# A change to a kernel

A Trainium2 kernel in raw Bass. Each change is traced through the code before it is run; then its result is given, and at the end why.

## The inputs

From the reference program:

~~~python
kernel_name = 'mk_xattn_seq_d4_seqx_r4_8806d8'
~~~

The reference program's inputs, by name, type and shape:

~~~text
x: float32 [8, 256, 320]
ctx_768: float32 [8, 120, 192]
L0_xattn_ln1_g: float32 [320]
L0_xattn_ln1_b: float32 [320]
L0_xattn_ln2_g: float32 [320]
L0_xattn_ln2_b: float32 [320]
L0_xattn_ln3_g: float32 [320]
L0_xattn_ln3_b: float32 [320]
L0_xattn_Wq1: float32 [320, 320]
L0_xattn_Wk1: float32 [320, 320]
L0_xattn_Wv1: float32 [320, 320]
L0_xattn_Wo1: float32 [320, 320]
L0_xattn_bo1: float32 [320]
L0_xattn_Wq2: float32 [320, 320]
L0_xattn_Wk2: float32 [192, 320]
L0_xattn_Wv2: float32 [192, 320]
L0_xattn_Wo2: float32 [320, 320]
L0_xattn_bo2: float32 [320]
L0_xattn_Wff1: float32 [320, 2560]
L0_xattn_bff1: float32 [2560]
L0_xattn_Wff2: float32 [1280, 320]
L0_xattn_bff2: float32 [320]
L1_xattn_n1_g: float32 [320]
L1_xattn_n1_b: float32 [320]
L1_xattn_q1: float32 [320, 320]
L1_xattn_k1: float32 [320, 320]
L1_xattn_v1: float32 [320, 320]
L1_xattn_o1_w: float32 [320, 320]
L1_xattn_o1_b: float32 [320]
L1_xattn_n2_g: float32 [320]
L1_xattn_n2_b: float32 [320]
L1_xattn_q2: float32 [320, 320]
L1_xattn_k2: float32 [192, 320]
L1_xattn_v2: float32 [192, 320]
L1_xattn_o2_w: float32 [320, 320]
L1_xattn_o2_b: float32 [320]
L1_xattn_n3_g: float32 [320]
L1_xattn_n3_b: float32 [320]
L1_xattn_ff_w1: float32 [320, 2560]
L1_xattn_ff_b1: float32 [2560]
L1_xattn_ff_w2: float32 [1280, 320]
L1_xattn_ff_b2: float32 [320]
L2_xattn_Wq: float32 [320, 320]
L2_xattn_Wk: float32 [192, 320]
L2_xattn_Wv: float32 [192, 320]
L2_xattn_Wk_ip: float32 [192, 320]
L2_xattn_Wv_ip: float32 [192, 320]
L2_xattn_Wo: float32 [320, 320]
L2_xattn_bo: float32 [320]
L3_xattn_Wq: float32 [320, 320]
L3_xattn_Wk: float32 [192, 320]
L3_xattn_Wv: float32 [192, 320]
L3_xattn_Wq_ca: float32 [4, 320]
L3_xattn_Wk_ca: float32 [192, 320]
L3_xattn_Wv_ca: float32 [192, 320]
L3_xattn_Wout: float32 [320, 320]
L3_xattn_b_out: float32 [320]
~~~

## The kernel

This version passes the check below. Parts that the changes do not touch are left out, as marked.

~~~python
from contextlib import ExitStack
import numpy as np
import concourse.bass as bass
from concourse import mybir
F32 = mybir.dt.float32
BF16 = mybir.dt.bfloat16
ACT = mybir.ActivationFunctionType
ALU = mybir.AluOpType
AX = mybir.AxisListType
RMAX = bass.bass_isa.ReduceOp.max
B, N, C, CTX, M = 8, 256, 320, 192, 120
HALVES = N // 128
CKS = [107, 107, 106]
XKS = [96, 96]
FF = 4 * C
FT = FF // 128
# ... lines 17 to 22 stand in the diff
    def __init__(self, heads, dh, pitch, per_tile, bw, block=None):
        self.h, self.dh, self.pitch, self.ht, self.bw = heads, dh, pitch, per_tile, bw
        self.nt = -(-heads // per_tile)
        self.rows = pitch * per_tile
        self.block = block or bw
        self.ot = heads * bw // 128
        self.per_bank = 2 * 128 // bw
        self.banks = -(-heads // self.per_bank)
        self.pairs = heads // 2
HQ = Heads(20, 16, 25, 5, 32)
# ... lines 33 to 35 left out
def rows(x, i, t):
    return x[:, bass.ds(i * (HALVES * C) + t * C, C)]
class Event:
    def __init__(self, sem, per, first=0):
        self.sem, self.per, self.first = sem, per, first
    def at(self, i, k):
        return self.sem, i * self.per + (k + self.first)
class Ring:
    def __init__(self, phase, name, tile, units, slots, tail=None):
        self.tile, self.units = tile, units
        self.tail = slots if tail is None else tail
        self.shift = 0 if tail is None else 1
        self.skipped = [len(range(u, self.tail, units)) * self.shift for u in range(units)]
        per = [len(range(u, slots, units)) for u in range(units)]
        self.fill = [phase.event(f"{name}_filled_{u}", per[u]) for u in range(units)]
        self.empty = [phase.event(f"{name}_read_{u}", per[u], first=1) for u in range(units)]
    def __getitem__(self, n):
        return self.tile[:, n % self.units]
    def filled(self, n):
        return self.fill[n % self.units].sem, 1
    def read(self, n):
        return self.empty[n % self.units].sem, 1
# ... lines 58 to 61 left out
    def filled_at(self, i, n):
        return self.count(self.fill, i, n, 1)
    def free_at(self, i, n):
        return self.count(self.empty, i, n, 0)
    def read_at(self, i, n):
        return self.count(self.empty, i, n, 1)
class Phase:
    def __init__(self, nc, name, G):
        self.nc, self.name, self.G, self.ctx = nc, name, G, ExitStack()
        self.loads, self.sems, self.started = [], [], []
# ... lines 72 to 81 left out
    def sb(self, name, shape, dt=F32):
        return self.ctx.enter_context(self.nc.sbuf_tensor(f"{self.name}_{name}", shape, dt))
    def event(self, name, per, first=0):
        self.sems.append(self.ctx.enter_context(self.nc.semaphore(f"{self.name}_{name}")))
        if first:
            self.started.append(self.sems[-1])
        return Event(self.sems[-1], per, first)
    def weight(self, name, dt=F32):
        src = self.G.dram[name]
# ... lines 91 to 98 stand in the diff
            sp.sem_inc(sem, 1)
        for t, src in self.loads:
            sp.dma_start(t[:], src).then_inc(self.loaded.sem, 16)
    def wait_loads(self, eng):
        eng.wait_ge(self.loaded.sem, 16 * len(self.loads))
class Norm:
    def __init__(self, P, slot, gb):
        self.P, self.slot, self.gb = P, slot, gb
        if gb is None:
            self.xnT = P.sb("xnT", [CKS[0], 3, N])
            self.xn = P.sb("xn", [128, HALVES, C])
            self.xn_ready = P.event("xn_ready", HALVES)
            return
        self.xnT = P.sb("xnT", [CKS[0], 3, N])
        self.stats = P.sb("stats", [128, HALVES, 6])
        self.waited = P.sb("waited", [128, HALVES])
        self.mv = P.sb("mv", [128, HALVES, 2])
        self.var = P.sb("var", [128, HALVES])
        self.rstd = P.sb("rstd", [128, HALVES])
        self.xn = P.sb("xn", [128, HALVES, C])
        self.stats_ready = P.event("stats_ready", HALVES)
        self.mv_ready = P.event("mv_ready", HALVES)
        self.var_ready = P.event("var_ready", 1)
        self.rstd_ready = P.event("rstd_ready", 1)
        self.xn_ready = P.event("xn_ready", HALVES)
# ... lines 124 to 150 left out
    def tensor(self, pe, i):
        P, u = self.P, self.P.ring[self.slot]
        pe.wait_ge(*P.ring.free_at(i, self.slot))
        for t in range(HALVES):
            pe.wait_ge(*self.xn_ready.at(i, t + 1))
            for k, ck in enumerate(CKS):
                last = P.nc.tensor.transpose(u[0:ck, k * N + t * 128:k * N + (t + 1) * 128],
                                             self.xn[:, t, sum(CKS[:k]):sum(CKS[:k + 1])], P.G.ident[:, :])
        last.then_inc(*P.ring.filled(self.slot))
    def vector_T(self, v, i):
        P, u = self.P, self.P.ring[self.slot]
# ... lines 162 to 171 left out
    def __init__(self, P):
        self.P = P
        self.now = P.sb("ctx_now", [XKS[0], 2, M])
        self.ready = P.event("ctx_ready", 1)
# ... lines 176 to 189 left out
        last = nc.tensor.matmul(out[0:c1 - c0, 0:C], src[0:ck, k, c0:c1], w[0:ck, k, :],
                                start=k == 0, stop=k == len(ks) - 1)
# ... lines 192 to 195 left out
    def __init__(self, P, hd, segments):
        self.hd, self.segments = hd, segments
        self.mpad = P.sb("mpad", [128, HALVES, hd.nt * hd.ht, hd.pitch])
        self.bias = P.sb("bias", [128, HALVES, hd.h, segments])
        self.sums = P.sb("sums", [128, HALVES, hd.h, segments])
        self.inverse = P.sb("inverse", [128, HALVES, hd.h, segments])
        self.ipad = P.sb("ipad", [128, HALVES, hd.h * segments, hd.block])
        self.qaug = P.sb("qaug", [hd.rows, hd.nt, N])
        self.E = P.sb("E", [128, 2, 1024])
        self.iT = P.sb("iT", [128, hd.ot, N])
class Attention:
    def __init__(self, P, name, hd, segments, key_tiles, scale, slot, work):
        self.P, self.hd, self.segments, self.tiles, self.scale = P, hd, segments, key_tiles, scale
        self.keys, self.ns = segments[-1][1], len(segments)
        self.work = work
        self.order = self.plan()
        with_slot = [item for item in self.order if item[0] in "STER"]
        self.slot = {item: slot + n for n, item in enumerate(with_slot)}
        self.slots = len(with_slot)
        self.oTn = P.sb(name + "oTn", [128, hd.ot, N])
        self.kM = P.sb(name + "kM", [hd.rows, hd.h, 128 * len(key_tiles) if len(key_tiles) > 1 else key_tiles[0]])
        self.kM_ready = P.event(name + "kM_ready", hd.h)
        self.max_ready = P.event(name + "max_ready", hd.pairs)
        self.bias_ready = P.event(name + "bias_ready", hd.pairs)
        self.inverse_ready = P.event(name + "inverse_ready", hd.banks)
        self.ipad_ready = P.event(name + "ipad_ready", hd.banks)
        self.pv_done = P.event(name + "pv_done", hd.pairs)
        self.obank_read = P.event(name + "obank_read", hd.banks, first=1)
# ... lines 224 to 227 left out
    def plan(self):
        hd, order = self.hd, []
# ... lines 230 to 255 left out
        while inv < hd.banks:
            order.append(("I", inv))
# ... lines 258 to 264 stand in the diff
                continue
            slot = self.slot[kind, n]
            u = ring[slot]
            pe.wait_ge(*ring.free_at(i, slot))
            if kind == "S":
                if n == 0:
                    pe.wait_ge(*ring.read_at(i, q_slot))
# ... lines 272 to 302 left out
                                                   P.G.ident[:, :])
            last.then_inc(*ring.filled(slot))
# ... lines 305 to 312 stand in the diff
                    self.tensor_pv(pe, i, V, n, W.E)
    def tensor_pv(self, pe, i, V, p, weights):
        P, nc, hd = self.P, self.P.nc, self.hd
        g = 2 * p // hd.per_bank
        if 2 * p % hd.per_bank == 0:
            pe.wait_ge(*self.obank_read.at(i, max(g - 1, 0)))
        pe.wait_ge(*P.ring.read_at(i, self.slot["E", p]))
# ... lines 320 to 329 left out
    def scalar(self, act, i):
        P, nc, hd, ring, W = self.P, self.P.nc, self.hd, self.P.ring, self.work
        for kind, n in self.order:
            if kind == "S":
                slot = self.slot[kind, n]
                act.wait_ge(*self.bias_ready.at(i, n + 1))
                for a in range(2):
                    for t in range(HALVES):
                        for s, (k0, k1) in enumerate(self.segments):
                            c = a * 512 + t * N
                            part = ring[slot][:, c + k0:c + k1]
                            last = nc.scalar.activation(part, part, ACT.Exp, bias=W.bias[:, t, 2 * n + a, s:s + 1],
                                                        scale=self.scale,
# ... lines 343 to 362 left out
        P, nc, hd = self.P, self.P.nc, self.hd
# ... lines 364 to 371 left out
    def vector(self, v, i, qT, midway=None, before_last_bank=None):
        P, nc, hd, ring, W = self.P, self.P.nc, self.hd, self.P.ring, self.work
        for kind, n in self.order:
# ... lines 375 to 408 left out
            elif kind == "M":
                w = min(2, hd.ot - 2 * n)
                v.wait_ge(*ring.read_at(i, self.slot["R", n]))
                v.wait_ge(*self.pv_done.at(i, self.last_pair_of_bank(n) + 1))
                nc.vector.tensor_tensor(self.oTn[:, 2 * n:2 * n + w, :].rearrange("p a n -> p (a n)"),
                                        P.G.obanks[:, n % 2, 0:w * N],
# ... lines 415 to 446 stand in the diff
        gb, w1, b1 = P.weight(name + "_gb"), P.weight(name + "_w1"), P.weight(name + "_b1")
# ... lines 448 to 456 stand in the diff
        ring = P.ring
        with nc.Block() as block:
# ... lines 459 to 462 left out
            def _(g):
                norm.gpsimd(g, 0)
                with g.Fori(0, B) as i:
                    norm.gpsimd(g, i + 1)
            @block.tensor
# ... lines 468 to 473 stand in the diff
                        u = ring[slot]
                        pe.wait_ge(*ring.free_at(i, slot))
                        if m == 0:
                            pe.wait_ge(*ring.read_at(i, norm.slot))
                        for part in range(2):
                            for a in range(2):
                                c = (part * FT + 2 * m + a) * 128
                                for k, ck in enumerate(CKS):
                                    last = nc.tensor.matmul(u[:, part * 512 + a * N:part * 512 + (a + 1) * N],
                                                            w1[0:ck, k, c:c + 128], norm.xnT[0:ck, k, :],
# ... lines 484 to 490 stand in the diff
                with act.Fori(0, B) as i:
                    for m in range(pairs):
                        act.wait_ge(*ring.filled_at(i, m))
                        if m >= 2:
                            act.wait_ge(*ring.read_at(i, m - 2))
                        for a in range(2):
                            c = FT + 2 * m + a
                            last = nc.scalar.activation(g_sb[:, m % 2, a, :],
                                                        ring[m][:, 512 + a * N:512 + (a + 1) * N],
                                                        gelu, bias=b1[:, c:c + 1])
                        last.then_inc(gelu_ready.sem, 1)
            @block.vector
            def _(v):
# ... lines 504 to 509 stand in the diff
                        v.wait_ge(*gelu_ready.at(i, m + 1))
                        for a in range(2):
# ... lines 512 to 515 left out
                        last.then_inc(*ring.read(m))
                    norm.vector_T(v, i + 1)
                    out.vector(v, i)
def attention_phase(nc, G, name, hd, norm_first, own_kv, segments, scale):
    P = Phase(nc, name, G)
    with P:
        gb = P.weight(name + "_gb") if norm_first else None
        two = len(segments) == 2
        wq, wo, bo = P.weight(name + "_wq"), P.weight(name + "_wo"), P.weight(name + "_bo")
# ... lines 525 to 529 left out
        masks = P.weight(name + "_masks")
        tiles = [128, 128] if own_kv else [M]
        V = P.sb("V", [128, len(tiles), hd.h, hd.bw])
# ... lines 533 to 541 stand in the diff
        zeroed = P.event("zeroed", 2)
        ring = P.ring
        with nc.Block() as block:
# ... lines 545 to 548 left out
            def _(g):
                nc.gpsimd.memset(work.mpad[:, :, :, :], 0.0).then_inc(zeroed.sem, 1)
                nc.gpsimd.memset(V[:, :, :, :], 0.0).then_inc(zeroed.sem, 1)
# ... lines 552 to 560 left out
            def _(pe):
                def projections(i):
# ... lines 563 to 570 left out
                    last.then_inc(*ring.filled(K))
                    pe.wait_ge(*ring.free_at(i, Q))
                    pe.wait_ge(*ring.read_at(i, XT))
                    project_T(nc, ring[Q], hd, wq, norm.xnT, CKS, 0, N).then_inc(*ring.filled(Q))
                    pe.wait_ge(*ring.free_at(i, VS))
# ... lines 576 to 579 left out
                    else:
                        for s, w in enumerate(wv):
                            last = project_rows(nc, ring[VS][:, s * 512:], ctx_rows.now, XKS, w, 0, M)
                    last.then_inc(*ring.filled(VS))
# ... lines 584 to 592 stand in the diff
            def _(act):
                def copies(i):
                    act.wait_ge(*ring.filled_at(i, K))
                    nc.scalar.activation(kT[:, :, :], ring[K][0:hd.rows, :]
                                         .rearrange("p (j n) -> p j n", n=N)[:, 0:hd.nt, 0:att.keys],
                                         ACT.Copy).then_inc(*ring.read(K))
                    act.wait_ge(*ring.filled_at(i, Q))
                    nc.scalar.activation(qT[:, :, :], ring[Q][0:hd.rows, 0:hd.nt * N]
                                         .rearrange("p (j n) -> p j n", n=N), ACT.Copy).then_inc(*ring.read(Q))
# ... lines 602 to 606 left out
            def _(v):
                def keys_and_values(i):
# ... lines 609 to 611 left out
                    if own_kv:
                        nc.vector.tensor_copy(V[:, 0, :, 0:hd.dh], heads(0, 128))
                        nc.vector.tensor_copy(V[:, 1, :, 0:hd.dh], heads(1, 128)).then_inc(*ring.read(VS))
                    elif not two:
                        nc.vector.tensor_copy(V[0:M, 0, :, 0:hd.dh], heads(0, M)).then_inc(*ring.read(VS))
                    else:
                        for s in range(2):
                            b0 = s * hd.block
                            last = nc.vector.tensor_scalar(V[0:M, 0, :, b0:b0 + hd.dh], heads(s, M),
                                                           key_mask[0:M, s:s + 1], None, ALU.mult)
                        last.then_inc(*ring.read(VS))
                P.wait_loads(v)
                v.wait_ge(zeroed.sem, 2)
# ... lines 625 to 630 stand in the diff
                    out.vector(v, i)
AMAX, AMAX_ALL, DELTA, INVERSE = 0, 3, 6, 9
SCORE, NEG_SCORE, NEG_INV_SCORE = 12, 13, 14
WMAX, WMAX_ALL, W_DELTA, OUT_SCALE = 15, 16, 17, 18
Q_LEVELS, W_LEVELS = 127.0, 255.0
def quantised_stores(nc, ctx, G):
    sb = lambda name, shape: ctx.enter_context(nc.sbuf_tensor(name, shape, F32))
    G.q_all = sb("q_all", [HQ.rows, B * HQ.nt * N])
    G.k_all = sb("k_all", [HQ.rows, B * HQ.nt * N])
    G.v_all = sb("v_all", [128, B * HALVES * C])
    G.max_all = sb("max_all", [128, B * HALVES * HQ.h])
    G.sum_all = sb("sum_all", [128, B * HALVES * HQ.h])
    G.row_all = sb("row_all", [128, B * HALVES * HQ.h, 3])
    G.scalars = sb("scalars", [128, 20])
def project_phase(nc, G, name, own_kv):
    P = Phase(nc, name + "_project", G)
    hd = HQ
    keys = N if own_kv else M
    ks = CKS if own_kv else XKS
    kp = min(keys, 128)
    halves = keys // kp
# ... lines 652 to 658 stand in the diff
        zeroed = P.event("zeroed", 2)
        copied = P.event("copied", 3)
        now_ready = P.event("now_ready", 3)
        amax_ready = P.event("amax_ready", 1, first=1)
        maxima_shared = P.event("maxima_shared", 1)
        step = P.event("scalar_step", 1)
        ring, S = P.ring, G.scalars
        with nc.Block() as block:
# ... lines 667 to 720 left out
            def _(v):
# ... lines 722 to 724 left out
                with v.Fori(0, B) as i:
# ... lines 726 to 733 left out
                    for slot in (Q, K, VS):
                        v.wait_ge(*ring.read_at(i, slot))
# ... lines 736 to 738 left out
                nc.vector.tensor_scalar(S[:, DELTA:DELTA + 3], S[:, AMAX_ALL:AMAX_ALL + 3], 1e-8, 1.0 / Q_LEVELS,
                                        ALU.max, ALU.mult).then_inc(step.sem, 1)
                v.wait_ge(step.sem, 1)
                nc.vector.reciprocal(S[:, INVERSE:INVERSE + 3], S[:, DELTA:DELTA + 3]).then_inc(step.sem, 1)
                nc.vector.scalar_tensor_tensor(out=S[:, SCORE:SCORE + 1], in0=S[:, DELTA:DELTA + 1],
                                               scalar=hd.dh ** -0.5, in1=S[:, DELTA + 1:DELTA + 2],
                                               op0=ALU.mult, op1=ALU.mult).then_inc(step.sem, 1)
                v.wait_ge(step.sem, 3)
                nc.vector.tensor_scalar(S[:, NEG_SCORE:NEG_SCORE + 1], S[:, SCORE:SCORE + 1], -1.0, None,
# ... lines 748 to 754 stand in the diff
        self.P, self.keys, self.masks, self.with_v = P, keys, masks, with_v
        self.kp = min(keys, 128)
        self.halves = keys // self.kp
        self.tq = P.sb("tq", [hd.rows, hd.nt, N])
        self.tk = P.sb("tk", [hd.rows, hd.nt, keys])
        self.q = P.sb("q_int", [hd.rows, hd.nt, N], BF16)
        self.k = P.sb("k_int", [hd.rows, hd.nt, keys], BF16)
        self.kM = P.sb("kM", [hd.rows, hd.h, keys], BF16)
        self.rounded = P.event("rounded", 2 + with_v)
        self.k_ready = P.event("k_ready", 1)
        self.q_ready = P.event("q_ready", hd.nt)
        self.kM_ready = P.event("kM_ready", hd.h)
        if with_v:
            self.tv = P.sb("tv", [128, self.halves, C])
            self.V = P.sb("V", [128, self.halves, hd.h, hd.bw], BF16)
            self.v_ready = P.event("v_ready", 1)
    def scalar(self, act, i):
        nc, G, hd = self.P.nc, self.P.G, HQ
# ... lines 773 to 775 left out
        for store, parts, size, dst, n in jobs:
            nc.scalar.activation(dst[0:parts, :, :].rearrange("p a b -> p (a b)"),
                                 store[0:parts, bass.ds(i % B * size, size)], ACT.Copy, bias=MAGIC,
                                 scale=G.scalars[0:parts, INVERSE + n:INVERSE + n + 1]) \
# ... lines 780 to 789 left out
    def vector_first(self, v):
        self.vector_k(v, 0)
        for j in range(HQ.nt):
            self.vector_q(v, 0, j)
# ... lines 794 to 800 stand in the diff
            self.vector_keys(v, i + 1, pair)
    def vector_keys(self, v, i, pair):
        nc, hd = self.P.nc, HQ
# ... lines 804 to 809 left out
    def vector_values(self, v, i):
        nc, hd = self.P.nc, HQ
        v.wait_ge(*self.rounded.at(i, 3))
        nc.vector.tensor_scalar(
            self.V[0:self.kp, :, :, 0:hd.dh],
            self.tv[0:self.kp, :, :].rearrange("p t (h d) -> p t h d", d=hd.dh), MAGIC, None, ALU.subtract) \
            .then_inc(self.v_ready.sem, 1)
def statistics_phase(nc, G, name, own_kv):
    P = Phase(nc, name + "_statistics", G)
# ... lines 819 to 825 stand in the diff
        sums = P.sb("sums", [128, HALVES, hd.h])
        max_ready = P.event("max_ready", hd.pairs)
        bias_ready = P.event("bias_ready", hd.pairs)
        kept = P.event("kept", 1, first=1)
        max_kept = P.event("max_kept", 1, first=1)
# ... lines 831 to 833 left out
        ring, S = P.ring, G.scalars
        size = HALVES * hd.h
        with nc.Block() as block:
# ... lines 837 to 866 left out
            def _(act):
                Z.scalar(act, 0)
                with act.Fori(0, B) as i:
                    for p in range(hd.pairs):
# ... lines 871 to 875 left out
                        for h in (2 * p, 2 * p + 1):
                            for t in range(HALVES):
                                c = (h % 2) * 512 + t * N
                                last = nc.scalar.activation(ring[p][:, c:c + keys], ring[p][:, c:c + keys], ACT.Exp,
                                                            bias=bias[:, t, h:h + 1],
                                                            scale=S[:, SCORE:SCORE + 1],
                                                            accum_out=sums[:, t, h:h + 1])
                        last.then_inc(*ring.read(p))
            @block.vector
            def _(v):
                P.wait_loads(v)
                Z.vector_first(v)
                tiles_at = {}
                for j in range(hd.nt):
                    tiles_at.setdefault(max(K_STEP + 1, ((j + 1) * hd.ht - 1) // 2), []).append(j)
                with v.Fori(0, B) as i:
                    for p in range(hd.pairs):
                        v.wait_ge(*ring.filled_at(i, p))
                        if p == 0:
                            v.wait_ge(*max_kept.at(i, 0))
# ... lines 896 to 912 left out
                nc.vector.tensor_scalar(S[:, W_DELTA:W_DELTA + 1], S[:, WMAX_ALL:WMAX_ALL + 1], 1e-8,
                                        1.0 / W_LEVELS, ALU.max, ALU.mult).then_inc(min_ready.sem, 1)
                v.wait_ge(min_ready.sem, 2)
                nc.vector.tensor_tensor(S[:, OUT_SCALE:OUT_SCALE + 1], S[:, W_DELTA:W_DELTA + 1],
                                        S[:, DELTA + 2:DELTA + 3], ALU.mult)
def apply_phase(nc, G, name, own_kv):
    P = Phase(nc, name + "_apply", G)
    hd, keys = HQ, N if own_kv else M
# ... lines 921 to 930 stand in the diff
        E_int = P.sb("E_int", [128, 2, 1024], BF16)
        oT = P.sb("oT", [128, hd.ot, N])
# ... lines 933 to 939 left out
        weights_ready = P.event("weights_ready", hd.pairs)
        pv_done = P.event("pv_done", hd.pairs)
        obank_read = P.event("obank_read", hd.banks, first=1)
        ring, S = P.ring, G.scalars
        last_pair = lambda g: min((g + 1) * hd.per_bank, hd.h) // 2 - 1
        with nc.Block() as block:
# ... lines 946 to 953 left out
            def _(pe):
                P.wait_loads(pe)
                def weights_times_v(i, p):
                    g = 2 * p // hd.per_bank
                    if 2 * p % hd.per_bank == 0:
                        pe.wait_ge(*obank_read.at(i, max(g - 1, 0)))
                    pe.wait_ge(*weights_ready.at(i, p + 1))
                    for k, kk in enumerate(key_tiles):
                        for a in range(2):
                            q = (2 * p + a) % hd.per_bank
                            row, col = q * hd.bw % 128, q * hd.bw // 128 * N
                            last = nc.tensor.matmul(G.obanks[row:row + hd.bw, g % 2, col:col + N],
                                                    Z.V[0:kk, k, 2 * p + a, :],
                                                    E_int[0:kk, p % 2, a * 512 + k * N:a * 512 + (k + 1) * N],
                                                    start=k == 0, stop=k == len(key_tiles) - 1,
                                                    skip_group_check=True)
                    last.then_inc(pv_done.sem, 1)
                def transpose_rows(i):
                    pe.wait_ge(*ring.free_at(i, T))
                    pe.wait_ge(*mpad_ready.at(i, 1))
                    for j in range(hd.nt):
                        for t in range(HALVES):
                            src = mpad[:, t * hd.h + j * hd.ht:t * hd.h + (j + 1) * hd.ht, :]
                            last = nc.tensor.transpose(ring[T][0:hd.rows, j * N + t * 128:j * N + (t + 1) * 128],
                                                       src.rearrange("p h c -> p (h c)"), G.ident[:, :])
                    last.then_inc(*ring.filled(T))
                def scores(i, p):
                    slot = E_SLOT[p]
                    pe.wait_ge(*Z.kM_ready.at(i, 2 * p + 2))
                    if p == 0:
                        pe.wait_ge(*ring.read_at(i, T))
                    pe.wait_ge(*ring.free_at(i, slot))
                    for a in range(2):
                        h = 2 * p + a
                        for k, kk in enumerate(key_tiles):
                            last = nc.tensor.matmul(ring[slot][0:kk, a * 512 + k * N:a * 512 + (k + 1) * N],
                                                    Z.kM[:, h, k * 128:k * 128 + kk],
                                                    qaug[:, h // hd.ht, :], start=True, stop=True)
                    last.then_inc(*ring.filled(slot))
# ... lines 993 to 1002 stand in the diff
                    weights_times_v(i, hd.pairs - 2)
# ... lines 1004 to 1019 stand in the diff
                        dst, src = pair_view(E[:, p % 2, :], M, 0, N), pair_view(ring[slot], M, 0, N)
# ... lines 1021 to 1036 stand in the diff
                nc.vector.scalar_tensor_tensor(out=logs[:, :], in0=logs[:, :],
                                               scalar=S[:, NEG_INV_SCORE:NEG_INV_SCORE + 1],
                                               in1=G.max_all[:, :], op0=ALU.mult, op1=ALU.subtract) \
                    .then_inc(split.sem, 1)
                done = 1
                for n in range(3):
                    v.wait_ge(split.sem, done)
                    nc.vector.tensor_copy(part[:, :], logs[:, :]).then_inc(split.sem, 1)
                    v.wait_ge(split.sem, done + 1)
# ... lines 1046 to 1048 left out
                v.wait_ge(split.sem, done)
# ... lines 1050 to 1055 left out
                def queries(i):
                    v.wait_ge(*ring.filled_at(i, T))
                    v.wait_ge(*Z.q_ready.at(i, hd.nt))
# ... lines 1059 to 1066 stand in the diff
                        dst, src = pair_view(E_int[:, p % 2, :], M, 0, N), pair_view(E[:, p % 2, :], M, 0, N)
                    nc.vector.tensor_scalar(dst, src, MAGIC, -MAGIC, ALU.add, ALU.add) \
                        .then_inc(weights_ready.sem, 1)
                rows_in(0)
# ... lines 1071 to 1103 stand in the diff
    text = M - CA
    with P:
        wq, wk, wv = P.weight("l3_wq"), P.weight("l3_wk"), P.weight("l3_wv")
        wq_ca, wk_ca, wv_ca = P.weight("l3_wq_ca"), P.weight("l3_wk_ca"), P.weight("l3_wv_ca")
        wq_o, wo, bo = P.weight("l3_wq_o"), P.weight("l3_wo"), P.weight("l3_bo")
        masks, pick = P.weight("l3_masks"), P.weight("l3_pick")
        V_text, V_x, V_ca = (P.sb(n, [128, t, hd.h, hd.bw]) for n, t in (("V_text", 1), ("V_x", 2), ("V_ca", 1)))
        work = Work(P, hd, 1)
        scale = float(hd.dh) ** -0.5
        to_x = Attention(P, "x_", hd, [(0, N)], [128, 128], scale, 0, work)
        Q_CA = to_x.slots
        to_text = Attention(P, "text_", hd, [(0, text)], [text], scale, Q_CA + 1, work)
# ... lines 1116 to 1123 stand in the diff
        qT, q_chT, q_caT = (P.sb(n, [hd.rows, hd.nt, N]) for n in ("qT", "q_chT", "q_caT"))
        kT = P.sb("kT", [hd.rows, hd.nt, text])
# ... lines 1126 to 1130 left out
        ring = P.ring
        with nc.Block() as block:
# ... lines 1133 to 1145 left out
            def _(pe):
                P.wait_loads(pe)
                pe.wait_ge(zeroed.sem, 7)
                def transpose(i):
                    pe.wait_ge(*xp_ready.at(i, HALVES))
                    pe.wait_ge(*ring.free_at(i, XT))
                    for t in range(HALVES):
                        for j in range(hd.nt):
                            src = xp[:, t, j * hd.ht:(j + 1) * hd.ht, :].rearrange("p h c -> p (h c)")
                            last = nc.tensor.transpose(
                                ring[XT][0:hd.rows, j * N + t * 128:j * N + (t + 1) * 128], src, G.ident[:, :])
                    last.then_inc(*ring.filled(XT))
                def projections(i):
# ... lines 1159 to 1168 left out
                    pe.wait_ge(*ring.free_at(i, VS))
                    project_rows(nc, ring[VS], ctx_rows.now, XKS, wv, 0, text)
                    project_rows(nc, ring[VS][:, 512:], ctx_rows.now, XKS, wv_ca, text, M) \
                        .then_inc(*ring.filled(VS))
                    pe.wait_ge(*ring.free_at(i, Q))
                    pe.wait_ge(*ring.read_at(i, XT))
                    project_T(nc, ring[Q], hd, wq, xT, [hd.rows] * hd.nt, 0, N).then_inc(*ring.filled(Q))
                    pe.wait_ge(*ring.free_at(i, Q_CH))
                    pe.wait_ge(*ring.read_at(i, PICK))
                    for j in range(hd.nt):
                        last = nc.tensor.matmul(ring[Q_CH][0:hd.rows, j * N:(j + 1) * N],
                                                wq_ca[:, j * hd.rows:(j + 1) * hd.rows], picked[:, :],
                                                start=True, stop=True)
# ... lines 1182 to 1197 stand in the diff
            @block.scalar
            def _(act):
                def copy(i, slot, dst, cols):
                    act.wait_ge(*ring.filled_at(i, slot))
                    src = ring[slot][0:hd.rows, :].rearrange("p (j n) -> p j n", n=N)[:, 0:hd.nt, cols]
                    nc.scalar.activation(dst[:, :, :], src, ACT.Copy).then_inc(*ring.read(slot))
# ... lines 1204 to 1216 left out
            def _(v):
# ... lines 1218 to 1225 left out
                def transposed(i):
# ... lines 1227 to 1230 left out
                    nc.vector.tensor_copy(picked[0:CA, :], ring[PICK][0:CA, 0:N]).then_inc(*ring.read(PICK))
                def keys_and_values(i):
# ... lines 1233 to 1239 left out
                    v.wait_ge(*ring.filled_at(i, VS))
                    for n, b0, V in ((text, 0, V_text), (CA, 512, V_ca)):
                        last = nc.vector.tensor_copy(V[0:n, 0, :, 0:hd.dh], ring[VS][0:n, b0:b0 + C]
                                                     .rearrange("p (h d) -> p h d", d=hd.dh))
# ... lines 1244 to 1249 stand in the diff
                    to_ca.vector(v, i, q_caT, None, lambda: transposed(i + 1))
                    keys_and_values(i + 1)
# ... lines 1252 to 1254 left out
def build(nc, dram, out):
    with ExitStack() as ctx:
        G = Globals()
        G.dram = dram
        G.x = ctx.enter_context(nc.sbuf_tensor("x_sb", [128, (B + 1) * HALVES * C], F32))
# ... lines 1260 to 1267 stand in the diff
            def _(sp):
                sp.dma_start(G.x[:, 0:B * HALVES * C].rearrange("p (t c) -> p t c", c=C),
# ... lines 1270 to 1312 left out
    at = 0
# ... lines 1314 to 1328 left out
    at = 0
# ... lines 1330 to 1360 left out
    ctx = a["ctx_768"]
# ... lines 1362 to 1399 left out
    queries = np.linspace(0, CTX - 1, N).astype(np.int64)
    d["l3_pick"] = tiles(np.eye(CTX, dtype=np.float32)[:, queries], XKS)
    return d
def kernel(**inputs):
# ... lines 1404 to 1407 left out
    dram = {name: nc.dram_tensor("in_" + name, a.shape, mybir.dt.from_np(a.dtype), kind="ExternalInput").ap()
# ... lines 1409 to 1413 left out
~~~

## The check

Each version is built for the chip and then run in the instruction-level simulator with its race detector on. The run must end, and the outputs must be finite and agree with the reference within bounds. A version can fail by a data race, a semaphore race, a deadlock, NaN or inf, wrong values, a read of memory that it has not written, or a refusal by the build. The simulator fills memory that was never written with NaN and refuses most reads of bytes that still belong to an earlier tile.

## Change 1, to the kernel above

~~~diff
--- before.py
+++ after.py
@@ -17,6 +17,7 @@
 MAGIC = 1.5 * 2.0 ** 23
 EPS = 1e-5
 UNITS = 3
+ALL_UNITS = 4
 IMG = 16
 CA = 4
 class Heads:
@@ -91,8 +92,8 @@
         t = self.sb("w_" + name, list(src.shape), dt)
         self.loads.append((t, src))
         return t
-    def start(self, slots, tail=None):
-        self.ring = Ring(self, "unit", self.G.units, UNITS, slots, tail)
+    def start(self, slots, tail=None, units=UNITS):
+        self.ring = Ring(self, "unit", self.G.units, units, slots, tail)
         self.loaded = self.event("loaded", 0)
     def load_all(self, sp):
         for sem in self.started:
@@ -258,7 +259,7 @@
             inv += 1
         order += [("R", g) for g in range(r, hd.banks)]
         return order + [("M", g) for g in range(m, hd.banks)]
-    def tensor(self, pe, i, qT, V, q_slot, x_read=None, before_last_products=None):
+    def tensor(self, pe, i, qT, V, q_slot, before_last_products=None):
         P, nc, hd, ring, W = self.P, self.P.nc, self.hd, self.P.ring, self.work
         for kind, n in self.order:
             if kind in "IM":
@@ -305,8 +306,6 @@
             if kind == "E":
                 if n == hd.pairs - 1 and before_last_products:
                     before_last_products()
-                if n == 1 and x_read:
-                    pe.wait_ge(*x_read)
                 if n >= 1:
                     self.tensor_pv(pe, i, V, n - 1, W.E)
                 if n == hd.pairs - 1:
@@ -415,32 +414,41 @@
                                         W.iT[:, 2 * n:2 * n + w, :].rearrange("p a n -> p (a n)"),
                                         ALU.mult).then_inc(self.obank_read.sem, 1)
 class Out:
-    def __init__(self, P, w, bias):
-        self.P, self.w, self.bias = P, w, bias
-        self.filled = P.event("product_filled", 1)
-        self.added = P.event("product_added", HALVES, first=1)
-    def free_at(self, i):
-        return self.added.at(i, 0)
-    def tensor(self, pe, i, sources, *needs):
-        P = self.P
+    def __init__(self, P, w, bias, slot):
+        self.P, self.w, self.bias, self.slot = P, w, bias, slot
+        self.added = P.event("product_added", HALVES)
+    def tensor_half(self, pe, i, t, sources, *needs):
+        P, ring = self.P, self.P.ring
         for need in needs:
             pe.wait_ge(*need)
+        if t == 0:
+            pe.wait_ge(*ring.free_at(i + 1, self.slot))
         tiles = [(src, j) for src, n in sources for j in range(n)]
+        for m, (src, j) in enumerate(tiles):
+            last = P.nc.tensor.matmul(ring[self.slot][:, t * 512:t * 512 + C], src[:, j, t * 128:(t + 1) * 128],
+                                      self.w[:, m, :], start=m == 0, stop=m == len(tiles) - 1)
+        if t == HALVES - 1:
+            last.then_inc(*ring.filled(self.slot))
+    def tensor(self, pe, i, sources, *needs):
+        self.tensor_half(pe, i, 0, sources, *needs)
+        self.tensor_half(pe, i, 1, sources)
+    def skip_tensor(self, pe, i):
+        pe.wait_ge(*self.P.ring.free_at(i, self.slot))
+        pe.sem_inc(*self.P.ring.filled(self.slot))
+    def skip_vector(self, v, i):
+        v.wait_ge(*self.P.ring.filled_at(i, self.slot))
+        v.sem_inc(*self.P.ring.read(self.slot))
+    def vector(self, v, i, scale=1.0):
+        P, nc, x, ring = self.P, self.P.nc, self.P.G.x, self.P.ring
+        v.wait_ge(*ring.filled_at(i + 1, self.slot))
         for t in range(HALVES):
-            for m, (src, j) in enumerate(tiles):
-                last = P.nc.tensor.matmul(P.G.obanks[:, t, 0:C], src[:, j, t * 128:(t + 1) * 128],
-                                          self.w[:, m, :], start=m == 0, stop=m == len(tiles) - 1)
-        last.then_inc(self.filled.sem, 1)
-    def vector(self, v, i, scale=1.0):
-        P, nc, x = self.P, self.P.nc, self.P.G.x
-        v.wait_ge(*self.filled.at(i, 1))
-        for t in range(HALVES):
-            nc.vector.scalar_tensor_tensor(out=rows(x, i, t), in0=P.G.obanks[:, t, 0:C],
-                                           scalar=scale, in1=rows(x, i, t), op0=ALU.mult, op1=ALU.add) \
-                .then_inc(self.added.sem, 1)
+            last = nc.vector.scalar_tensor_tensor(out=rows(x, i, t), in0=ring[self.slot][:, t * 512:t * 512 + C],
+                                                  scalar=scale, in1=rows(x, i, t), op0=ALU.mult, op1=ALU.add)
+            last.then_inc(self.added.sem, 1)
         v.wait_ge(*self.added.at(i, HALVES))
         for t in range(HALVES):
-            nc.vector.tensor_tensor(rows(x, i, t), rows(x, i, t), self.bias[:, :], ALU.add)
+            last = nc.vector.tensor_tensor(rows(x, i, t), rows(x, i, t), self.bias[:, :], ALU.add)
+        last.then_inc(*ring.read(self.slot))
 def feed_forward_phase(nc, G, name, gelu):
     P = Phase(nc, name, G)
     with P:
@@ -448,9 +456,10 @@
         w2, b2 = P.weight(name + "_w2"), P.weight(name + "_b2")
         pairs = FT // 2
         XT = pairs
-        P.start(pairs + 1, tail=XT)
+        OUT = XT + 1
+        P.start(OUT + 1, tail=XT)
         norm = Norm(P, XT, gb)
-        out = Out(P, w2, b2)
+        out = Out(P, w2, b2, OUT)
         g_sb = P.sb("gelu", [128, 2, 2, N])
         hidden = P.sb("hidden", [128, FT, N])
         gelu_ready = P.event("gelu_ready", pairs)
@@ -468,6 +477,7 @@
             def _(pe):
                 P.wait_loads(pe)
                 norm.tensor(pe, 0)
+                out.skip_tensor(pe, 0)
                 with pe.Fori(0, B) as i:
                     for m in range(pairs):
                         slot = m
@@ -484,7 +494,7 @@
                                                             start=k == 0, stop=k == 2)
                         last.then_inc(*ring.filled(slot))
                     norm.tensor(pe, i + 1)
-                    out.tensor(pe, i, [(hidden, FT)], ring.read_at(i, pairs - 1), out.free_at(i))
+                    out.tensor(pe, i, [(hidden, FT)], ring.read_at(i, pairs - 1))
             @block.scalar
             def _(act):
                 P.wait_loads(act)
@@ -504,6 +514,7 @@
                 P.wait_loads(v)
                 norm.vector_rows(v, 0)
                 norm.vector_T(v, 0)
+                out.skip_vector(v, 0)
                 with v.Fori(0, B) as i:
                     norm.vector_rows(v, i + 1)
                     for m in range(pairs):
@@ -533,9 +544,10 @@
         work = Work(P, hd, len(segments))
         att = Attention(P, "", hd, segments, tiles, scale, 0, work)
         XT, K, Q, VS = range(att.slots, att.slots + 4)
-        P.start(VS + 1, tail=XT)
+        OUT = VS + 1
+        P.start(OUT + 1, tail=XT)
         norm = Norm(P, XT, gb)
-        out = Out(P, wo, bo)
+        out = Out(P, wo, bo, OUT)
         ctx_rows = ContextRows(P)
         qT = P.sb("qT", [hd.rows, hd.nt, N])
         kT = P.sb("kT", [hd.rows, hd.nt, att.keys])
@@ -584,9 +596,10 @@
                 P.wait_loads(pe)
                 norm.tensor(pe, 0)
                 projections(0)
+                out.skip_tensor(pe, 0)
                 with pe.Fori(0, B) as i:
                     pe.wait_ge(*ring.read_at(i, VS))
-                    att.tensor(pe, i, qT, V, Q, out.free_at(i), lambda: norm.tensor(pe, i + 1))
+                    att.tensor(pe, i, qT, V, Q, lambda: norm.tensor(pe, i + 1))
                     projections(i + 1)
                     out.tensor(pe, i, [(att.oTn, hd.ot)], att.obank_read.at(i, hd.banks))
             @block.scalar
@@ -625,6 +638,7 @@
                 norm.vector_rows(v, 0)
                 norm.vector_T(v, 0)
                 keys_and_values(0)
+                out.skip_vector(v, 0)
                 with v.Fori(0, B) as i:
                     att.vector(v, i, qT, lambda: norm.vector_rows(v, i + 1), lambda: norm.vector_T(v, i + 1))
                     keys_and_values(i + 1)
@@ -652,7 +666,7 @@
     with P:
         gb, wq, wk, wv = (P.weight(name + s) for s in ("_gb", "_wq", "_wk", "_wv"))
         XT, Q, K, VS = range(4)
-        P.start(4)
+        P.start(4, units=ALL_UNITS)
         norm = Norm(P, XT, gb)
         ctx_rows = ContextRows(P)
         amax_now = P.sb("amax_now", [128, 3])
@@ -748,7 +762,7 @@
                                         ALU.mult).then_inc(step.sem, 1)
                 v.wait_ge(step.sem, 4)
                 nc.vector.reciprocal(S[:, NEG_INV_SCORE:NEG_INV_SCORE + 1], S[:, NEG_SCORE:NEG_SCORE + 1])
-K_STEP = 3
+K_STEP = 5
 class Quantised:
     def __init__(self, P, keys, masks, with_v):
         hd = HQ
@@ -794,7 +808,7 @@
         for pair in range(HQ.pairs):
             self.vector_keys(v, 0, pair)
     def vector_ahead(self, v, i, p):
-        done = lambda p: max(0, min(p + 1, 2 * (p - K_STEP)))
+        done = lambda p: max(0, min(p + 1, HQ.pairs, 2 * (p - K_STEP)))
         if p == K_STEP:
             self.vector_k(v, i + 1)
         for pair in range(done(p - 1), done(p)):
@@ -819,7 +833,7 @@
     hd, keys = HQ, N if own_kv else M
     with P:
         masks = P.weight("hq_masks")
-        P.start(hd.pairs)
+        P.start(hd.pairs, units=ALL_UNITS)
         Z = Quantised(P, keys, masks, 0)
         maxima = P.sb("maxima", [128, HALVES, hd.h])
         bias = P.sb("bias", [128, HALVES, hd.h])
@@ -921,10 +935,13 @@
     key_tiles = [128, 128] if own_kv else [M]
     with P:
         masks, wo, bo = P.weight("hq_masks3"), P.weight(name + "_wo"), P.weight(name + "_bo")
-        T, E_SLOT = hd.pairs - 2, [hd.pairs - 1, hd.pairs] + list(range(hd.pairs - 2))
-        P.start(hd.pairs + 1, tail=T)
+        AHEAD = 4
+        T = hd.pairs - AHEAD
+        OUT = T + 3
+        E_SLOT = [T + 1, T + 2, T + 4, T + 5] + list(range(T))
+        P.start(T + 6, tail=T)
         Z = Quantised(P, keys, masks, 1)
-        out = Out(P, wo, bo)
+        out = Out(P, wo, bo, OUT)
         mpad = P.sb("mpad", [128, HALVES * hd.h, hd.pitch])
         qaug = P.sb("qaug", [hd.rows, hd.nt, N], BF16)
         E = P.sb("E", [128, 2, 1024])
@@ -993,10 +1010,14 @@
                 transpose_rows(0)
                 scores(0, 0)
                 scores(0, 1)
+                out.skip_tensor(pe, 0)
+                scores(0, 2)
+                pe.wait_ge(*Z.v_ready.at(0, 1))
+                weights_times_v(0, 0)
+                scores(0, 3)
+                weights_times_v(0, 1)
                 with pe.Fori(0, B) as i:
-                    pe.wait_ge(*Z.v_ready.at(i, 1))
-                    pe.wait_ge(*out.free_at(i))
-                    for p in range(2, hd.pairs):
+                    for p in range(AHEAD, hd.pairs):
                         scores(i, p)
                         weights_times_v(i, p - 2)
                     transpose_rows(i + 1)
@@ -1004,16 +1025,24 @@
                     scores(i + 1, 0)
                     weights_times_v(i, hd.pairs - 1)
                     scores(i + 1, 1)
-                    out.tensor(pe, i, [(oT, hd.ot)], obank_read.at(i, hd.banks))
+                    out.tensor_half(pe, i, 0, [(oT, hd.ot)], obank_read.at(i, hd.banks))
+                    scores(i + 1, 2)
+                    pe.wait_ge(*Z.v_ready.at(i + 1, 1))
+                    weights_times_v(i + 1, 0)
+                    out.tensor_half(pe, i, 1, [(oT, hd.ot)])
+                    scores(i + 1, 3)
+                    weights_times_v(i + 1, 1)
             @block.scalar
             def _(act):
                 nc.scalar.activation(logs[:, :], G.sum_all[:, :], ACT.Ln, scale=S[:, W_DELTA:W_DELTA + 1]) \
                     .then_inc(log_ready.sem, 1)
-                def exponentials(i, p):
+                def exponentials(i, p, before=0):
                     slot = E_SLOT[p]
                     act.wait_ge(*ring.filled_at(i, slot))
                     if p >= 2:
                         act.wait_ge(*weights_ready.at(i, p - 1))
+                    elif before:
+                        act.wait_ge(*weights_ready.at(i - 1, before))
                     if own_kv:
                         dst, src = E[:, p % 2, :], ring[slot][:, :]
                     else:
@@ -1021,16 +1050,15 @@
                     nc.scalar.activation(dst, src, ACT.Exp, scale=S[0:key_tiles[0], SCORE:SCORE + 1]) \
                         .then_inc(*ring.read(slot))
                 Z.scalar(act, 0)
-                exponentials(0, 0)
-                exponentials(0, 1)
+                for p in range(AHEAD):
+                    exponentials(0, p)
                 with act.Fori(0, B) as i:
-                    for p in range(2, hd.pairs):
+                    for p in range(AHEAD, hd.pairs):
                         exponentials(i, p)
-                        if p == 2:
+                        if p == AHEAD:
                             Z.scalar(act, i + 1)
-                    for p in range(2):
-                        act.wait_ge(*weights_ready.at(i, hd.pairs - 1 + p))
-                        exponentials(i + 1, p)
+                    for p in range(AHEAD):
+                        exponentials(i + 1, p, hd.pairs - 1 + p)
             @block.vector
             def _(v):
                 v.wait_ge(log_ready.sem, 1)
@@ -1059,8 +1087,12 @@
                     nc.vector.tensor_tensor(qaug[:, :, :].rearrange("p j n -> p (j n)"),
                                             Z.q[:, :, :].rearrange("p j n -> p (j n)"),
                                             ring[T][0:hd.rows, :], ALU.add).then_inc(*ring.read(T))
-                def weights(i, p):
+                def weights(i, p, before=0):
                     v.wait_ge(*ring.read_at(i, E_SLOT[p]))
+                    if p >= 2:
+                        v.wait_ge(*pv_done.at(i, p - 1))
+                    elif before:
+                        v.wait_ge(*pv_done.at(i - 1, before))
                     if own_kv:
                         dst, src = E_int[:, p % 2, :], E[:, p % 2, :]
                     else:
@@ -1071,33 +1103,38 @@
                 Z.vector_first(v)
                 Z.vector_values(v, 0)
                 queries(0)
-                weights(0, 0)
-                weights(0, 1)
+                for p in range(3):
+                    weights(0, p)
+                out.skip_vector(v, 0)
+                weights(0, 3)
                 with v.Fori(0, B) as i:
+                    def bank(g):
+                        w = min(2, hd.ot - 2 * g)
+                        v.wait_ge(*pv_done.at(i, last_pair(g) + 1))
+                        nc.vector.tensor_copy(oT[:, 2 * g:2 * g + w, :].rearrange("p a n -> p (a n)"),
+                                              G.obanks[:, g % 2, 0:w * N]).then_inc(obank_read.sem, 1)
                     banks = 0
-                    for p in range(2, hd.pairs + 2):
-                        if p < hd.pairs:
-                            v.wait_ge(*pv_done.at(i, p - 1))
-                            weights(i, p)
-                            Z.vector_ahead(v, i, p)
+                    for p in range(AHEAD, hd.pairs):
+                        weights(i, p)
                         if banks < hd.banks and p >= last_pair(banks) + 2:
-                            w = min(2, hd.ot - 2 * banks)
-                            v.wait_ge(*pv_done.at(i, last_pair(banks) + 1))
-                            nc.vector.tensor_copy(oT[:, 2 * banks:2 * banks + w, :].rearrange("p a n -> p (a n)"),
-                                                  G.obanks[:, banks % 2, 0:w * N]).then_inc(obank_read.sem, 1)
+                            bank(banks)
                             banks += 1
-                        if p == hd.pairs - 4:
+                        Z.vector_ahead(v, i, p)
+                        if p == hd.pairs - 3:
                             rows_in(i + 1)
+                        if p == hd.pairs - 2:
                             for j in range(hd.nt):
                                 Z.vector_q(v, i + 1, j)
-                        if p == hd.pairs - 1:
-                            queries(i + 1)
-                        if p == hd.pairs + 1:
-                            Z.vector_values(v, i + 1)
-                    for p in range(2):
-                        v.wait_ge(*pv_done.at(i, hd.pairs - 1 + p))
-                        weights(i + 1, p)
+                    queries(i + 1)
+                    for g in range(banks, hd.banks):
+                        bank(g)
+                    weights(i + 1, 0, hd.pairs - 1)
+                    Z.vector_ahead(v, i, hd.pairs)
+                    Z.vector_values(v, i + 1)
+                    weights(i + 1, 1, hd.pairs)
+                    weights(i + 1, 2)
                     out.vector(v, i, S[:, OUT_SCALE:OUT_SCALE + 1])
+                    weights(i + 1, 3)
 def channel_attention_phase(nc, G, name):
     P = Phase(nc, name, G)
     hd = HC
@@ -1116,8 +1153,9 @@
         to_ca = Attention(P, "ca_", hd, [(0, CA)], [128], scale, Q_CA + 1 + to_text.slots, work)
         behind = Q_CA + 1 + to_text.slots + to_ca.slots
         XT, K, K_CA, PICK, VS, Q, Q_CH = range(behind, behind + 7)
-        P.start(behind + 7, tail=XT)
-        out = Out(P, wo, bo)
+        OUT = behind + 7
+        P.start(OUT + 1, tail=XT)
+        out = Out(P, wo, bo, OUT)
         ctx_rows = ContextRows(P)
         xp = P.sb("xp", [128, HALVES, hd.nt * hd.ht, hd.pitch])
         xT = P.sb("xT", [hd.rows, hd.nt, N])
@@ -1182,16 +1220,17 @@
                     last.then_inc(*ring.filled(Q_CH))
                 transpose(0)
                 projections(0)
+                out.skip_tensor(pe, 0)
                 with pe.Fori(0, B) as i:
                     pe.wait_ge(*V_x_ready.at(i, 1))
-                    to_x.tensor(pe, i, q_chT, V_x, Q_CH, out.free_at(i))
+                    to_x.tensor(pe, i, q_chT, V_x, Q_CH)
                     pe.wait_ge(*ring.free_at(i, Q_CA))
                     pe.wait_ge(*to_x.obank_read.at(i, hd.banks))
                     project_T(nc, ring[Q_CA], hd, wq_o, to_x.oTn, [128] * hd.ot, 0, N) \
                         .then_inc(*ring.filled(Q_CA))
                     pe.wait_ge(*ring.read_at(i, VS))
                     to_text.tensor(pe, i, qT, V_text, Q)
-                    to_ca.tensor(pe, i, q_caT, V_ca, Q_CA, None, lambda: transpose(i + 1))
+                    to_ca.tensor(pe, i, q_caT, V_ca, Q_CA, lambda: transpose(i + 1))
                     projections(i + 1)
                     out.tensor(pe, i, [(to_text.oTn, hd.ot), (to_ca.oTn, hd.ot)],
                                to_ca.obank_read.at(i, hd.banks))
@@ -1244,6 +1283,7 @@
                     last.then_inc(*ring.read(VS))
                 transposed(0)
                 keys_and_values(0)
+                out.skip_vector(v, 0)
                 with v.Fori(0, B) as i:
                     to_x.vector(v, i, q_chT)
                     to_text.vector(v, i, qT, lambda: padded_rows(i + 1))
@@ -1260,8 +1300,8 @@
         G.ctxT = ctx.enter_context(nc.sbuf_tensor("ctxT_sb", [XKS[0], (B + 1) * 2, M], F32))
         G.ident = ctx.enter_context(nc.sbuf_tensor("ident_sb", [128, 128], F32))
         G.mhalf = ctx.enter_context(nc.sbuf_tensor("mhalf", [128, HALVES], F32))
-        G.units = ctx.enter_context(nc.psum_tensor("units", [128, UNITS, 1024], F32))
-        G.obanks = ctx.enter_context(nc.psum_tensor("obanks", [128, 2, 512], F32))
+        G.units = ctx.enter_context(nc.psum_tensor("units", [128, ALL_UNITS, 1024], F32))
+        G.obanks = G.units[:, UNITS, :].rearrange("p (b n) -> p b n", b=2)
         with Phase(nc, "start", G) as P, nc.Block() as block:
             loaded = P.event("loaded", 0).sem
             @block.sync
~~~

### Trace

1. The hunks in order.
- `ALL_UNITS = 4`; `start` gains `units`.
- `Attention.tensor` drops `x_read` and the wait at `n == 1`.
- `Out` moves from `obanks` to a ring slot, with `tensor_half`, `skip_tensor` and `skip_vector`; `product_filled` goes and `added` loses its initial 1.
- Feed-forward, attention and channel attention each get a tail slot `OUT` plus skips in the prologues.
- The project and statistics phases run the ring on 4 units.
- `K_STEP` goes from 3 to 5, and `done` gets a clamp at `HQ.pairs`.
- The apply phase gets `AHEAD = 4`, T=6, OUT=9, E_SLOT=[7,8,10,11,0..5], a split `out`, new waits in `exponentials` and `weights`, and an extra `Z.vector_ahead(v, i, hd.pairs)`.
- `G.units` becomes [128,4,1024]; `G.obanks` becomes a view of unit 3.

2. PSUM space. 4 × 1024 × 4 B = 16384 B per partition, which is the whole 16 KiB. Earlier it was 12288 + 4096, the same total. Unit 3 covers banks 6 and 7, and `rearrange("p (b n) -> p b n", b=2)` gives n=512, one 2 KiB bank each. The three-unit rings index `n % 3` and never reach unit 3. It fits.

3. Feed-forward ring: pairs=5, XT=5, OUT=6. Unit 0 carries slots 0, 3, 6; unit 2 carries 2, 5. The PE fills 0..4, then 5, then 6, so order within a unit holds. Does `skip_tensor` raise a fill count beside an unfinished matmul? It first waits `free_at(i, slot)`, meaning every earlier use of that unit was read. `skip_vector` waits `filled_at` before raising the read count. In the loop `out` uses index i+1, the trip after the skipped one. The first addition raises `added` in each half, `added.at(i, HALVES)` is 2i+2, and the last bias add signals `ring.read`. Both PSUM reads precede that wait, so release is late enough.

4. Removed wait `x_read`. It kept the next weights-times-V from overwriting `out`'s product in `obanks`. `out` now writes `ring[self.slot]`. The remaining users are attention banks: `out.tensor` still waits `att.obank_read.at(i, hd.banks)` (or `to_ca.obank_read`) on the PE before the next trip. `oTn` is rewritten by the vector engine only after its own `filled_at(i + 1, OUT)` wait. This removal is covered.

5. Project phase with four units: VS=3 no longer shares a unit with XT=0. Can `xnT` be overwritten during projection? The vector engine waits `read_at(i, slot)` for Q, K and VS in each trip, and those reads follow the projections. The PE lines there are left out, so its own XT wait cannot be confirmed.

6. Statistics phase ring: 10 slots on 4 units, unit 0 holding 0,4,8 and unit 3 holding 3,7. The phase has no `Out`, and nothing printed there touches `obanks`.

7. `K_STEP = 5`. Heads(20,...) gives pairs = 10. `done(p) = max(0, min(p + 1, 10, 2 * (p - 5)))`: p=5 gives 0, p=6 gives 2, p=7 gives 4, p=8 gives 6, p=9 gives 8, p=10 gives 10. The old values with 3 were p=3: 0, 4: 2, 5: 4, 6: 6, 7: 8, 8: 9 (min with p+1), 9: 10. Thus the old formula finished all ten pairs at p=9, and the new one needs a call at p=10.

8. Who makes that call? Apply does: `Z.vector_ahead(v, i, hd.pairs)`. Statistics runs `for p in range(hd.pairs)`, p = 0..9; its `vector_ahead` line lies in unprinted lines 896-912, which the diff leaves alone. Could that code already call with p=10? Under the old formula `done(10) = min(11, 14) = 11`, so pair 10 would be asked for, heads 20 and 21 of a 20-head `kM`. Passing code cannot have done that. Calls up to p=9 were exactly complete before, and now leave pairs 8 and 9 of trip i+1 unwritten.

9. Consequence in semaphore values. `kM_ready` has `per = hd.h = 20`, and each pair needs 2 increments, as `kM_ready.at(i, 2 * p + 2)` in apply shows. The prologue gives 20. Each statistics trip now gives 16: 36 after trip 0, 52 after trip 1. The PE's wait for pair p of trip i, taken in the form printed for apply, is 20i + 2p + 2.
- Trip 1: pairs 0..7 need 22..36, present. Pair 8 needs 38; the vector engine at p=6 of trip 1 raises it to 40, so the PE passes with stale `kM` for pair 8. Pair 9 needs 40, likewise.
- Trip 2: starts at 52. Pair 5 needs 52 and passes. Pair 6 needs 54. The next increments come at p=6 of trip 2, behind `v.wait_ge(*v_filled)` in effect, printed as `v.wait_ge(*ring.filled_at(i, p))`, which needs the PE's pair 6. Each waits on the other.

10. Is there a race before trip 2? A `kM` overwrite of pair q happens at p ≥ q+1 after `filled_at(i, p)`, so the PE has finished pair q. One engine makes the increments in a fixed order, and the shortage makes the PE's waits later, not earlier, except for pairs that nobody rewrites. No unordered access follows. The stale pairs in trip 1 give finite wrong values, visible only if the run ends. `tiles_at` becomes 6,6,7,9 for the four query tiles, all within p ≤ 9.

11. Apply ring. PE fill order is 0..5, 6 (T), 7, 8, 9 (OUT), 10, 11; units 0,1,2 repeat cleanly. `weights(i+1, 0)` waits `pv_done.at(i, 9)`, which the PE issues before `scores(i + 1, 0)`. `vector_values(i + 1)` follows the last `bank`, which waits for all ten products, so `V` is free. `weights(i+1, 2)` waits for product 0 of i+1, which needs `v_ready`, already given. `out.vector` comes after, and half 1 precedes `scores(i+1, 3)`. No cycle here, and `done(10)` completes `kM`.

12. Weighing. The ring slot for `out`, the PSUM view and the apply schedule hold. The statistics phase loses four `kM_ready` increments per trip, which leads to a standstill at trip 2, pair 6, on every schedule. The remaining doubt is the unprinted PE wait and call. Wrong values from stale keys would be the alternative if the PE did not stop. The forecast is a deadlock.

Verdict before the run: it deadlocks (chance of passing: 7 in 100).

### Result

The version deadlocked.

~~~text
DeadlockException: Deadlock detected!
simulate(): machine quiescent with 14 timeline(s) still parked — deadlock:
  Core 0: PE waits for DVE, DVE waits for PE.
  The program has branches, so an instruction said to be still to come may never run.
  Core 0: PE is stuck at I-479 (RegisterAlu, just before kernel.py:877): l0s_statistics_kM_ready (Sem134) is 52 and must be >= 54. DVE I-732 (TensorScalarPtr, kernel.py:821) adds 1 on each pass of its loop, and DVE is stuck in that loop at I-724; 15 more instructions would add to it.
  Core 0: DVE is stuck at I-724 (TensorReduce, kernel.py:910): l0s_statistics_unit_filled_2 (Sem124) is 5 and must be >= 6. PE I-442 (Matmult, kernel.py:877) adds 1 on each pass of its loop, and PE is stuck in that loop at I-479; 1 more instruction would add to it.
  Core 0: ACT is stuck at I-589 (Activation, kernel.py:893): l0s_statistics_bias_
~~~

## Trying a fix

Steps 8 and 9 found this: `l0s_statistics_kM_ready` at 52, needing 54, is trip 2, pair 6, and DVE awaits `unit_filled_2`. The ACT line is cut. A repair must make `done(9)` equal 10; the shared formula can, keeping `K_STEP = 5`.

~~~diff
--- before.py
+++ after.py
@@ -809,5 +809,5 @@
             self.vector_keys(v, 0, pair)
     def vector_ahead(self, v, i, p):
-        done = lambda p: max(0, min(p + 1, HQ.pairs, 2 * (p - K_STEP)))
+        done = lambda p: max(0, min(p + 1, HQ.pairs, 3 * (p - K_STEP)))
         if p == K_STEP:
             self.vector_k(v, i + 1)
~~~

`done` now runs 0, 3, 6, 9, 10 for p = 5 to 9, so each statistics trip raises `kM_ready` by 20. Pair q is still rewritten only at p >= q, after its scores are done. The call at `hd.pairs` in apply becomes empty, and no space total moves. A remaining risk is a fault in the apply phase, which the deadlock hid; its printed waits close without a cycle, so passing is likely. Chance of passing: 85 in 100.

The patched version passed the check.

The run confirms that the new formula ends the deadlock and that apply, which the deadlock hid, also passes; the version was not run on a chip. It cures the shortage in the statistics phase and adds no wait. Apply had no shortage, because its call at `hd.pairs` completed the ten pairs. The sentence that a repair must make `done(9)` equal 10 is too strict: a call `Z.vector_ahead(v, i, hd.pairs)` after the statistics loop, as in apply, would also complete them (not run). It gives up the change's placement of pairs 8 and 9 in apply after `weights(i + 1, 0, hd.pairs - 1)`: they now come in the loop. The call `Z.vector_ahead(v, i, hd.pairs)` does nothing and could go.

## Why change 1 failed

The code's own semaphore arithmetic decides the case: a wait counted at 20 increments per trip needs 20 from each trip, so `done` must reach 10 at a phase's last call. With `K_STEP = 3` the old `done(9)` was min(10, 12) = 10, which protected both loops. The Trainium skill's hang-debugging page lists unsatisfiable semaphore waits as a cause of hangs, so a chip would stop too (not run).

The trace in hindsight. The forecast was right, and steps 7 to 9 decided it; their arithmetic holds when recounted. Step 11's fill order holds only for first writes: `scores(i + 1, 2)` signals slot 10 before `tensor_half(pe, i, 1, ...)` signals slot 9, which is harmless because the two slots lie in different units. Step 9's `v.wait_ge(*v_filled)` is no printed line, but the true wait is quoted beside it. Step 8 inferred the unprinted statistics call, and step 9 borrowed apply's wait form; the two stuck values bear both out. Step 5 left the project phase's PE wait open. The patched version keeps those four units and passed the check, so the simulator has no objection there. Step 9's stale pairs 8 and 9 are the same fault's other effect, and the patch removes them.

To carry over. When a look-ahead constant shared by two loops is changed, evaluate its progress formula at each loop's last call and compare the increments per trip with the count that the waits assume.
